# A change to a kernel

A Trainium2 kernel in raw Bass. Each change is traced through the code before it is run; then its result is given, and at the end why.

## The inputs

The reference program's inputs, by name, type and shape:

~~~text
x: float32 [32, 56, 128]
ctx_1024: float32 [32, 1500, 128]
fside_1x16xSxS2_0: float32 [1, 16, 56, 1500]
g_xattn: float32 [2]
g_ffn: float32 [2]
L0_xattn_w_out: float32 [128, 128]
L0_ffn_router_w: float32 [128, 8]
L0_ffn_router_b: float32 [8]
L0_ffn_W1: float32 [8, 128, 64]
L0_ffn_b1: float32 [8, 64]
L0_ffn_W2: float32 [8, 64, 128]
L0_ffn_b2: float32 [8, 128]
L1_xattn_scale_factor: float32 []
L1_ffn_W_router: float32 [128, 8]
L1_ffn_b_router: float32 [8]
L1_ffn_W1: float32 [8, 128, 512]
L1_ffn_b1: float32 [8, 512]
L1_ffn_W2: float32 [8, 512, 128]
L1_ffn_b2: float32 [8, 128]
~~~

## The kernel

This version passes the check below. Parts that the changes do not touch are left out, as marked.

~~~python
from contextlib import ExitStack
import concourse.bass as bass
from concourse import mybir
ACT = mybir.ActivationFunctionType
ALU = mybir.AluOpType
AX = mybir.AxisListType
F32 = mybir.dt.float32
F16 = mybir.dt.float16
P = 128
B, S, D, S2 = 32, 56, 128, 1500
H = 16
HD = D // H
T = B * S
ROWS = H * S
TILES = ROWS // P
KP = 125
KC = S2 // KP
TH = 3
KT = S2 // TH
CT = KC // TH
KE = KP + 1
KTE = CT * KE
GH = 4
NG = H // GH
GR = GH * S
GD = GH * HD
TERMS = 3
STACKED = 16 * TERMS * NG
ST = TERMS * GD
TT = T // P
NQ = 4
TQ = T // NQ
E = 8
F0, F1 = 64, 512
EPS = 1e-5
BANK = 512
RING = 4
HALF = 64
SCALE0 = HD ** -0.5
ROUTE_EXP = 13
ROUTE_STEPS = 18
def pieces(t):
    out, r = [], t * P
    while r < (t + 1) * P:
        g = r // GR
        n = min((g + 1) * GR, (t + 1) * P) - r
        at = r - t * P
        if n < P:
            n = 64 if n >= 64 and at % 64 == 0 else 32
        out.append((g, r, n))
        r += n
    return out
def flamingo(nc, x, ctx_, bias, g_xattn, g_ffn, w_out, r_w0, r_b0, w1_0, b1_0, w2_0, b2_0, scale1,
             r_w1, r_b1, w1_1, b1_1, w2_1, b2_1, ident, ident16, diag4, diag4h, row_q, row_head,
             sel0, sel1, mean_w, centre_w, rank, out):
    with ExitStack() as stack:
        def sb(name, shape, dt=F32):
            return stack.enter_context(nc.sbuf_tensor(name, shape, dt))
        def sem(name):
            return stack.enter_context(nc.semaphore(name))
# ... lines 61 to 83 left out
        id_sb = sb("id_sb", [P, P])
        id16_sb = sb("id16_sb", [P, P], F16)
        diag4_sb = sb("diag4_sb", [P, GH])
        diag4h_sb = sb("diag4h_sb", [P, GH], F16)
        rowq_sb = sb("rowq_sb", [P, TILES, S], F16)
        rowhead_sb = sb("rowhead_sb", [P, TILES, P], F16)
        mean_sb = sb("mean_sb", [P, P])
        centre_sb = sb("centre_sb", [P, P])
        std = sb("std", [P, 2, TT])
        rank_sb = sb("rank_sb", [P, E])
        gates_in = sb("gates_in", [P, 4])
        gates = sb("gates", [P, 4])
        scale_sb = sb("scale_sb", [P, 1])
        eps_sb = sb("eps_sb", [P, 1])
# ... lines 98 to 100 left out
        w20_sb = sb("w20_sb", [P, E // 2, D])
        B1R = E // 2 + E * F1 // P
        b1_rows = sb("b1_rows", [B1R, P])
        b1T = sb("b1T", [P, B1R])
        b10_sb = b1T[:, 0:E // 2]
        b11_sb = b1T[:, E // 2:B1R].rearrange("p (e k) -> p e k", e=E)
        b2_sb = sb("b2_sb", [E, 2, D])
        bias_flat = bias_sb[:, :, :].rearrange("p a n -> p (a n)")
# ... lines 109 to 125 left out
        kst_parts = [kst_f[:, KC * D * i:KC * D * (i + 1)] for i in range(3)]
        kv2 = [[kv[:, 0, :], kv[:, 1, :]], kst_parts[0:2], [kst_parts[2], kvx[:, :]],
               [qst_f[:, 0:KC * D], qst_f[:, KC * D:2 * KC * D]]]
        q2 = sb("q2", [P, 2, 2, HALF])
        o2 = sb("o2", [P, D])
        r2 = sb("r2", [P, 1])
        xin = sc[:, :, :].rearrange("p a n -> p (a n)")[:, 0:T].rearrange("p (i d) -> p i d", d=D)
        ps_s = stack.enter_context(nc.psum_tensor("ps_s", [P, TH, BANK], F32))
        ps_t = stack.enter_context(nc.psum_tensor("ps_t", [P, TH, BANK], F32))
        ps_o = stack.enter_context(nc.psum_tensor("ps_o", [P, BANK], F32))
        ps_m = stack.enter_context(nc.psum_tensor("ps_m", [P, BANK], F32))
        ps_kt = ps_m[:, :].bitcast(F16).rearrange("p (a n) -> p a n", a=2)
        pv_acc = ps_o[:, 0:GR]
        r_acc = ps_o[:, 256:256 + S]
        passed = sem("passed")
        early_in = sem("early_in")
        consts_in = sem("consts_in")
        x_in = sem("x_in")
        bias_in = sem("bias_in")
        xT_raw = sem("xT_raw")
        xT_done = sem("xT_done")
        b1_raw = sem("b1_raw")
        b1_done = sem("b1_done")
        eps_set = sem("eps_set")
        gates_done = sem("gates_done")
        ln_cent = sem("ln_cent")
        ln_sq = sem("ln_sq")
        ln_out = sem("ln_out")
        ln_var = sem("ln_var")
        ln_std = sem("ln_std")
        ln_inv = sem("ln_inv")
        ln_diag = sem("ln_diag")
        ln_spread = sem("ln_spread")
        ln_done = sem("ln_done")
        q_high = sem("q_high")
        q_low = sem("q_low")
# ... lines 162 to 166 left out
        k_low = sem("k_low")
# ... lines 168 to 212 left out
        q2_done = sem("q2_done")
        t2_raw = sem("t2_raw")
        e2_act = sem("e2_act")
        e2_dve = sem("e2_dve")
        scored2 = sem("scored2")
        negmax2 = sem("negmax2")
        probs2 = sem("probs2")
        pv2 = sem("pv2")
        inv2 = sem("inv2")
        normal2 = sem("normal2")
        o2_raw = sem("o2_raw")
        updated2 = sem("updated2")
        out_raw = sem("out_raw")
        out_sb = sem("out_sb")
        stored = sem("stored")
        early = [(id_sb[:, :], ident), (mean_sb[:, :], mean_w), (centre_sb[:, :], centre_w)]
        consts = [
            (id16_sb[:, :], ident16), (diag4_sb[:, :], diag4), (diag4h_sb[0:ST, :], diag4h), (rowq_sb[:, :, :], row_q),
            (rowhead_sb[:, :, :], row_head), (wout_sb[:, :], w_out),
            (gates_in[:, 0:2], g_xattn.partition_broadcast(P)), (gates_in[:, 2:4], g_ffn.partition_broadcast(P)),
            (scale_sb[:, :], scale1.partition_broadcast(P)),
            (rank_sb[:, :], rank),
            (rw_sb[:, 0, :], r_w0), (rw_sb[:, 1, :], r_w1),
            (rb_sb[:, 0, :], r_b0.partition_broadcast(P)), (rb_sb[:, 1, :], r_b1.partition_broadcast(P)),
            (w10_sb[:, :, :], w1_0.rearrange("e d f -> d e f")),
            (w20_sb[:, :, :], w2_0.rearrange("(i e) f d -> (e f) i d", e=2)),
            (b1_rows[0:E // 2, :], b1_0.rearrange("(i e) f -> i (e f)", e=2)),
            (b1_rows[E // 2:B1R, :], b1_1.rearrange("e (k p) -> (e k) p", p=P)),
            (b2_sb[:, 0, :], b2_0), (b2_sb[:, 1, :], b2_1),
        ]
        CONSTS = 16 * len(consts)
        ctx_v = ctx_.rearrange("b (c p) d -> b p c d", p=KP)
        bias_v = bias.rearrange("a h q k -> (a h q) k").rearrange("(t p) k -> p t k", p=P)
        def third(j):
            return slice(CT * D * j, CT * D * (j + 1))
        def transposed(u, t, q):
            if u == 1 and t == 0:
                return ptX[0:KP, CT * P * q:CT * P * (q + 1)].rearrange("p (c r) -> p c r", r=P)
            return ptT[0:KP, :].rearrange("p (c r) -> p c r", r=ROWS)[:, CT * q:CT * (q + 1), P * t:P * (t + 1)]
        def rounds(eng, body, n):
            body(0, 0, 0, 2, first=True)
            with eng.Fori(0, n // RING - 1) as i:
                for d in range(1, RING + 1):
                    body(RING * i + d, d % RING, i + d // RING, 2)
            for left in (2, 1, 0):
                body(n - 1 - left, RING - 1 - left, n // RING - 1, left)
        def ahead(b, w, k, d):
            return b + d, (w + d) % RING, k + (w + d) // RING
        NORM_IN = [(xT_done, NQ), (updated, B), (mixed0, NQ), (updated2, B // 2)]
        def chunk(c):
            return slice(TQ * c, TQ * (c + 1))
        def norm_cols(c):
            return slice(BANK * c, min(BANK * (c + 1), T))
        def centred(c):
            bank = ps_s[:, c, :] if c < TH else ps_t[:, 0, :]
            return bank[:, 0:min(BANK, T - BANK * c)]
        def spread_std(c):
            return (ps_t[:, 1, :], ps_t[:, 2, :], ps_o[:, :], ps_m[:, :])[c][:, 0:min(BANK, T - BANK * c)]
        variances = ps_m[:, BANK - TT:BANK]
        def norm_tensor(pe, r):
            sem_in, n_in = NORM_IN[r]
            pe.wait_ge(sem_in, n_in)
            for c in range(NQ):
                pe.matmul(centred(c), centre_sb[:, :], resid[:, norm_cols(c)], start=True, stop=True).then_inc(ln_cent, 1)
            for i in range(TT):
                if i % 4 == 0:
                    pe.wait_ge(ln_sq, NQ * r + i // 4 + 1)
                last = pe.matmul(variances[:, i:i + 1], sq[:, P * i:P * (i + 1)], mean_sb[:, 0:1], start=True, stop=True)
            last.then_inc(ln_var, 1)
            for c in range(NQ):
                pe.wait_ge(ln_diag, TT * r + min(4 * (c + 1), TT))
                pe.matmul(spread_std(c), mean_sb[:, :], diag[:, norm_cols(c)], start=True, stop=True).then_inc(ln_spread, 1)
        def norm_scalar(act, r):
            for c in range(NQ):
                act.wait_ge(ln_out, NQ * r + c + 1)
                act.activation(sq[:, norm_cols(c)], normed[:, norm_cols(c)], ACT.Square).then_inc(ln_sq, 1)
            act.wait_ge(eps_set, 1)
            act.wait_ge(ln_var, r + 1)
            act.activation(std[:, 0, :], variances, ACT.Sqrt, bias=eps_sb[:, 0:1], scale=1.0 / D ** 2).then_inc(ln_std, 1)
        def norm_vector(dve, r):
# ... lines 293 to 298 left out
            for i in range(TT):
                dve.tensor_scalar(diag[:, P * i:P * (i + 1)], id_sb[:, :], std[:, 1, i:i + 1], None, ALU.mult).then_inc(ln_diag, 1)
            for c in range(NQ):
                dve.wait_ge(ln_out, NQ * r + c + 1)
                dve.wait_ge(ln_spread, NQ * r + c + 1)
                dve.tensor_tensor(normed[:, norm_cols(c)], normed[:, norm_cols(c)], spread_std(c), ALU.mult).then_inc(ln_done, 1)
        def four_tiles(i):
            bank = ps_s[:, i // 4, :] if i < 4 * TH else ps_t[:, 0, :]
            return bank[:, P * (i % 4):P * (i % 4 + 1)]
        def route_tensor(pe, layer):
            pe.wait_ge(ln_done, NQ * (2 * layer + 2))
            for i in range(TT):
                last = pe.matmul(ps_o[:, E * i:E * (i + 1)], normed[:, P * i:P * (i + 1)], rw_sb[:, layer, :], start=True, stop=True)
            last.then_inc(logits, 1)
            pe.wait_ge(routed, layer + 1)
            for i in range(TT):
                last = pe.transpose(four_tiles(i)[0:E, :], rt[2][:, i, :], id_sb[:, :])
            last.then_inc(wT_raw, 1)
        def route_scalar(act, layer):
            act.wait_ge(route_step, ROUTE_STEPS * layer + ROUTE_EXP)
            act.activation(rm[:, 3, :], rm[:, 2, :], ACT.Exp).then_inc(route_exp, 1)
        def route_vector(dve, layer):
            step = [ROUTE_STEPS * layer]
            def link(instruction):
                step[0] += 1
                instruction.then_inc(route_step, 1)
                dve.wait_ge(route_step, step[0])
            def per_token(v):
                return v.unsqueeze(2).broadcast_to([P, TT, E])
            def one_hot(dst, src, top):
                link(dve.tensor_reduce(rm[:, top, :], src[:, :, :], axis=AX.X, op=ALU.max))
                link(dve.tensor_tensor(dst[:, :, :], src[:, :, :], per_token(rm[:, top, :]), ALU.is_equal))
                link(dve.tensor_tensor(dst[:, :, :], dst[:, :, :], rank_sb[:, :].unsqueeze(1).broadcast_to([P, TT, E]), ALU.mult))
                link(dve.tensor_reduce(rm[:, 1, :], dst[:, :, :], axis=AX.X, op=ALU.max))
                link(dve.tensor_tensor(dst[:, :, :], dst[:, :, :], per_token(rm[:, 1, :]), ALU.is_equal))
# ... lines 334 to 355 left out
        PAIRS = E // 2
        def y0_bank(c):
            return (ps_o if c % 2 else ps_m)[:, 0:TQ]
# ... lines 359 to 362 left out
            def output(k):
                c, i = divmod(k, PAIRS)
                if i == 0:
                    if c >= 2:
                        pe.wait_ge(mixed0, c - 1)
                    pe.matmul(y0_bank(c), b2_sb[:, 0, :], wT[:, chunk(c)], start=True, stop=False)
                pe.wait_ge(weighted, k + 1)
                pe.matmul(y0_bank(c), w20_sb[:, i, :], mix[:, 2 + k % 2, :], start=False, stop=i == PAIRS - 1).then_inc(y_part, 1)
# ... lines 371 to 382 left out
        def mixture0_scalar(act):
            route_scalar(act, 0)
            for k in range(NQ * PAIRS):
                act.wait_ge(hidden0, k + 1)
                if k >= 2:
                    act.wait_ge(weighted, k - 1)
                act.activation(mix[:, k % 2, :], ps_s[:, k % 2, 0:TQ], ACT.Gelu, bias=b10_sb[:, k % PAIRS:k % PAIRS + 1]).then_inc(gelu_done, 1)
# ... lines 390 to 404 left out
        def turned_before(p, left):
            return T2 * p + 4 * TH - (2 * TH if left == 0 else 0)
        def act_before(p, left):
            return A2 * p + 4 * (TH - 1) - (2 * (TH - 1) if left == 0 else 0)
        def dve_before(p, left):
            return V2 * p + 4 - (2 if left == 0 else 0)
        def second_attention_sync(sp):
            def load(p, w):
                for u in range(2):
                    sp.dma_start(kv2[w][u][0:KP, :].rearrange("p (c d) -> p c d", d=D),
                                 ctx_v[bass.ds(2 * p + u, 1), :, :, :].rearrange("a p c d -> p (a c) d")).then_inc(ctx2_in[w][u], 16)
            sp.wait_ge(attended, B)
            for dst, src in ((sel0_sb, sel0), (sel1_sb, sel1)):
                sp.dma_start(dst, src).then_inc(late_in, 16)
            for p in range(RING):
                load(p, p)
            for dst, src in ((w11_sb, w1_1.rearrange("e d f -> d e f")),
                             (w21_sb, w2_1.rearrange("e (k p) d -> p e k d", p=P))):
                sp.dma_start(dst, src).then_inc(w1_in, 16)
            with sp.Fori(0, NP2 // RING - 1) as i:
                for d in range(1, RING + 1):
                    p = RING * i + d
                    sp.wait_ge(pv2, p)
                    sp.sem_inc(passed, 1)
                    load(p + RING - 1, (d - 1) % RING)
            for c in range(NQ):
                n = min(4, TT - 4 * c)
                sp.wait_ge(out_sb, c + 1)
                sp.dma_start(out.rearrange("b s d -> (b s) d")[4 * P * c:4 * P * c + P * n, :].rearrange("(i p) d -> p i d", p=P),
                             xin[:, 4 * c:4 * c + n, :]).then_inc(stored, 16)
            sp.wait_ge(stored, 16 * NQ)
        def second_attention_pool(pool):
            pool.wait_ge(ln_done, NQ * 3)
            pool.memset(q2[:, :, :, :], 0.0).then_inc(q2_zero, 1)
            pool.wait_ge(q2_zero, 1)
            def queries(p, r):
                pool.tensor_tensor(q2[:, r, :, 0:S], normed[:, bass.ds(2 * S * p, 2 * S)].rearrange("p (u q) -> p u q", u=2),
                                   scale_sb[:, 0:1].unsqueeze(2).broadcast_to([P, 2, S]), ALU.mult).then_inc(q2_done, 1)
            queries(0, 0)
            queries(1, 1)
            def pair(p, w, k, left, first=False):
                if left > 1:
                    pool.wait_ge(scored2, p + 1)
                    queries(p + 2, w % 2)
            rounds(pool, pair, NP2)
        def second_attention_scalar(act):
            def key_out(r, u, count):
                for j in range(TH - 1):
                    act.wait_ge(t2_raw, count + j + 1)
                    act.activation(k2T[:, r, u, KT * j:KT * (j + 1)], ps_t[:, j, 0:KT], ACT.Copy).then_inc(e2_act, 1)
            def exponent(p, r):
                act.wait_ge(negmax2, p + 1)
                act.activation(sc[:, r, :].rearrange("p (j n) -> p j n", j=TH), ps_s[:, :, 0:KT], ACT.Exp, bias=negmax[:, 0:1],
                               accum_out=rowsum[:, r, 0:1]).then_inc(probs2, 1)
            act.wait_ge(ln_done, NQ * 3)
            for u in range(2):
                key_out(0, u, TH * u)
            exponent(0, 0)
            for u in range(2):
                key_out(1, u, TH * (2 + u))
            def pair(p, w, k, left, first=False):
                before = turned_before(p, left)
                for q in range(TH - 1):
                    act.wait_ge(t2_raw, before + q + 1)
                    act.activation(p2T[0:KP, CT * q:CT * (q + 1), :], ps_t[0:KP, q, :].rearrange("p (c n) -> p c n", n=P),
                                   ACT.Copy).then_inc(e2_act, 1)
                if left > 1:
                    key_out(w % 2, 0, before + TH)
                if left > 0:
                    exponent(p + 1, (w + 1) % 2)
                if left > 1:
                    key_out(w % 2, 1, before + 2 * TH)
            rounds(act, pair, NP2)
        def second_attention_vector(dve):
            def key_out(r, u, count):
                dve.wait_ge(t2_raw, count + TH)
                dve.tensor_copy(k2T[:, r, u, 2 * KT:3 * KT], ps_t[:, 2, 0:KT]).then_inc(e2_dve, 1)
            def maximum(p):
                dve.wait_ge(scored2, p + 1)
                dve.tensor_reduce(negmax[:, 0:1], ps_s[:, :, 0:KT], axis=AX.XY, op=ALU.max, negate=True).then_inc(negmax2, 1)
            def update(p):
                dve.wait_ge(o2_raw, p + 1)
                r = resid[:, bass.ds(2 * S * p, 2 * S)].rearrange("p (u q) -> p u q", u=2)
                dve.scalar_tensor_tensor(out=r, in0=ps_m[:, 0:P].rearrange("p (u q) -> p u q", u=2)[:, :, 0:S],
                                         scalar=gates[:, 1:2], in1=r, op0=ALU.mult, op1=ALU.add).then_inc(updated2, 1)
            for u in range(2):
                key_out(0, u, TH * u)
            maximum(0)
            for u in range(2):
                key_out(1, u, TH * (2 + u))
            def pair(p, w, k, left, first=False):
                before = turned_before(p, left)
                if left > 0:
                    maximum(p + 1)
                dve.wait_ge(t2_raw, before + TH)
                dve.tensor_copy(p2T[0:KP, 2 * CT:3 * CT, :], ps_t[0:KP, 2, :].rearrange("p (c n) -> p c n", n=P)).then_inc(e2_dve, 1)
                if not first:
                    update(p - 1)
                if left > 1:
                    key_out(w % 2, 0, before + TH)
                dve.wait_ge(probs2, p + 1)
                dve.reciprocal(r2[:, 0:1], rowsum[:, w % 2, 0:1]).then_inc(inv2, 1)
                dve.wait_ge(inv2, p + 1)
                dve.wait_ge(pv2, p + 1)
                dve.tensor_scalar(o2[:, :], ps_o[:, 0:D], r2[:, 0:1], None, ALU.mult).then_inc(normal2, 1)
                if left > 1:
                    key_out(w % 2, 1, before + 2 * TH)
            rounds(dve, pair, NP2)
            update(NP2 - 1)
        def second_attention_tensor(pe):
            def bank_free(j, act_count, dve_count):
                if j < TH - 1:
                    pe.wait_ge(e2_act, act_count - (TH - 1) + j + 1)
                else:
                    pe.wait_ge(e2_dve, dve_count)
            def turn_keys(w, k, u, act_count, dve_count):
                pe.wait_ge(ctx2_in[w][u], 16 * (k + 1))
                for j in range(TH):
                    if not isinstance(act_count, int) or act_count > 0:
                        bank_free(j, act_count, dve_count)
                    for c in range(CT):
                        cc = CT * j + c
                        last = pe.transpose(ps_t[:, j, KP * c:KP * (c + 1)], kv2[w][u][0:KP, D * cc:D * (cc + 1)], id_sb[0:KP, 0:KP])
                    last.then_inc(t2_raw, 1)
            def scores(p, r, act_count, dve_count):
                pe.wait_ge(q2_done, p + 1)
                pe.wait_ge(e2_act, act_count)
                pe.wait_ge(e2_dve, dve_count)
                if not isinstance(p, int) or p > 0:
                    pe.wait_ge(probs2, p)
                for j in range(TH):
                    for u in range(2):
                        last = pe.matmul(ps_s[HALF * u:HALF * (u + 1), j, 0:KT], q2[:, r, u, :], k2T[:, r, u, KT * j:KT * (j + 1)],
                                         start=True, stop=True)
                last.then_inc(scored2, 1)
            def turn_output(p):
                pe.wait_ge(normal2, p + 1)
                pe.transpose(ps_m[:, 0:P], o2[:, :], id_sb[:, :]).then_inc(o2_raw, 1)
            pe.wait_ge(ln_done, NQ * 3)
            for u in range(2):
                turn_keys(0, 0, u, (TH - 1) * u, u)
            scores(0, 0, 2 * (TH - 1), 2)
            for u in range(2):
                turn_keys(1, 0, u, (TH - 1) * (2 + u), 2 + u)
            def pair(p, w, k, left, first=False):
                acts, dves = act_before(p, left), dve_before(p, left)
                if left > 0:
                    scores(p + 1, (w + 1) % 2, acts, dves)
                pe.wait_ge(probs2, p + 1)
                for q in range(TH):
                    bank_free(q, acts, dves)
                    for c in range(CT):
                        cc = CT * q + c
                        last = pe.transpose(ps_t[0:KP, q, P * c:P * (c + 1)], sc[:, w % 2, KP * cc:KP * (cc + 1)], id_sb[:, :])
                    last.then_inc(t2_raw, 1)
                if not first:
                    turn_output(p - 1)
                _, w2, k2 = ahead(p, w, k, 2)
                if left > 1:
                    turn_keys(w2, k2, 0, acts + (TH - 1), dves + 1)
                for c in range(KC):
                    if c % CT == 0:
                        q = c // CT
                        if q < TH - 1:
                            pe.wait_ge(e2_act, acts + q + 1)
                        else:
                            pe.wait_ge(e2_dve, dves + 1)
                    for u in range(2):
                        last = pe.matmul(ps_o[HALF * u:HALF * (u + 1), 0:D], p2T[0:KP, c, HALF * u:HALF * (u + 1)],
                                         kv2[w][u][0:KP, D * c:D * (c + 1)], start=c == 0, stop=c == KC - 1)
                last.then_inc(pv2, 1)
                if left > 1:
                    turn_keys(w2, k2, 1, acts + 2 * (TH - 1), dves + 2)
            rounds(pe, pair, NP2)
            turn_output(NP2 - 1)
        FK = F1 // P
        def chunks(eng, body):
            body(0, first=True)
            with eng.Fori(1, NQ) as c:
                body(c)
        def tokens(c):
            return bass.ds(TQ * c, TQ)
        def hidden_bank(f):
            return (ps_s[:, f, 0:TQ] if f < TH else ps_t[:, 0, 0:TQ])
        def y1_bank(e):
            return (ps_o if e % 2 else ps_m)[:, 0:TQ]
        def mixture1_tensor(pe):
            route_tensor(pe, 1)
            pe.wait_ge(wT_done, 2 * NQ)
            pe.wait_ge(w1_in, 32)
            def output(k, e, f):
                if f == 0 and (not isinstance(k, int) or k >= 2):
                    pe.wait_ge(y_mul, k - 1)
                pe.wait_ge(hid_dve if f % 2 else hid_act, FK // 2 * k + f // 2 + 1)
                last = pe.matmul(y1_bank(e), w21_sb[:, e, f, :], mix[:, FK * (e % 2) + f, :], start=f == 0, stop=f == FK - 1)
                if f == FK - 1:
                    last.then_inc(y_done, 1)
            def body(c, first=False):
                for e in range(E):
                    k = E * c + e
                    start = first and e == 0
                    for f in range(FK):
                        if not start:
# ... lines 608 to 624 left out
            for i in range(TT):
                last = pe.transpose(four_tiles(i), resid[:, P * i:P * (i + 1)], id_sb[:, :])
                if i % 4 == 3 or i == TT - 1:
                    last.then_inc(out_raw, 1)
        def mixture1_scalar(act):
            route_scalar(act, 1)
            def body(c, first=False):
                for e in range(E):
                    k = E * c + e
                    for f in range(0, FK, 2):
                        act.wait_ge(hidden1, FK * k + f + 1)
                        if not isinstance(k, int) or k >= 2:
                            act.wait_ge(y_done, k - 1)
                        act.activation(mix[:, FK * (e % 2) + f, :], hidden_bank(f), ACT.Relu, bias=b11_sb[:, e, f:f + 1]).then_inc(hid_act, 1)
                    act.wait_ge(spread1, k + 1)
                    if not isinstance(k, int) or k >= 2:
                        act.wait_ge(y_mul, k - 1)
                    act.activation(mix[:, 2 * FK + e % 2, :], ps_t[:, 1, 0:TQ], ACT.Copy).then_inc(spread_out, 1)
            chunks(act, body)
        def mixture1_vector(dve):
            route_vector(dve, 1)
            prod, total = mix[:, 2 * FK + 2, :], mix[:, 2 * FK + 3, :]
            def weigh(k, e):
                dve.wait_ge(y_done, k + 1)
                dve.wait_ge(spread_out, k + 1)
                if not isinstance(k, int) or k >= 1:
                    dve.wait_ge(y_add, k)
                dve.tensor_tensor(prod, y1_bank(e), mix[:, 2 * FK + e % 2, :], ALU.mult).then_inc(y_mul, 1)
                dve.wait_ge(y_mul, k + 1)
                dve.tensor_tensor(total, total, prod, ALU.add).then_inc(y_add, 1)
            def finish(c):
                dve.wait_ge(y_add, E * (c + 1))
                r = resid[:, tokens(c)]
                dve.scalar_tensor_tensor(out=r, in0=total, scalar=gates[:, 3:4], in1=r, op0=ALU.mult, op1=ALU.add).then_inc(mixed1, 1)
            def body(c, first=False):
                for e in range(E):
                    k = E * c + e
                    for f in range(1, FK, 2):
                        dve.wait_ge(hidden1, FK * k + f + 1)
                        if not isinstance(k, int) or k >= 2:
                            dve.wait_ge(y_done, k - 1)
                        dve.tensor_scalar(mix[:, FK * (e % 2) + f, :], hidden_bank(f), b11_sb[:, e, f:f + 1], 0.0,
                                          ALU.add, ALU.max).then_inc(hid_dve, 1)
                    if not (first and e == 0):
                        weigh(k - 1, (e - 1) % E)
                    if e == 0:
                        if not first:
                            finish(c - 1)
                            dve.wait_ge(mixed1, c)
                        dve.wait_ge(b2_sum, c + 1)
                        dve.tensor_copy(total, ps_t[:, 2, 0:TQ]).then_inc(acc_set, 1)
                        dve.wait_ge(acc_set, c + 1)
            chunks(dve, body)
            weigh(E * NQ - 1, E - 1)
            finish(NQ - 1)
            for c in range(NQ):
                n = min(4, TT - 4 * c)
                dve.wait_ge(out_raw, c + 1)
                bank = ps_s[:, c, :] if c < TH else ps_t[:, 0, :]
                dve.tensor_copy(xin[:, 4 * c:4 * c + n, :].rearrange("p i d -> p (i d)"), bank[:, 0:P * n]).then_inc(out_sb, 1)
        block = stack.enter_context(nc.Block())
        def batches(eng, batch):
            rounds(eng, batch, B)
        @block.sync
        def _(sp):
            def load_keys(b, w):
                sp.dma_start(ring[w][0:KP, :].rearrange("p (c d) -> p c d", d=D),
                             ctx_v[bass.ds(b, 1), :, :, :].rearrange("a p c d -> p (a c) d")).then_inc(keys_in[w], 16)
            def stack_keys(b, u):
                sp.wait_ge(kt_done, TH * (b + 1))
                if not isinstance(b, int) or b > 1:
                    if not isinstance(b, int):
                        sp.sem_inc(passed, 1)
                    sp.wait_ge(scored, TH * TILES * (b - 1))
                for term, half in enumerate((0, 0, 1)):
                    for g in range(NG):
                        sp.dma_start(kst[GD * term:GD * (term + 1), u, KTE * TH * g:KTE * TH * (g + 1)],
                                     kT16[GD * g:GD * (g + 1), half, :]).then_inc(kst_in, 16)
            for dst, src in early:
                sp.dma_start(dst, src).then_inc(early_in, 16)
            sp.dma_start(xin, x.rearrange("b s d -> (b s) d").rearrange("(i p) d -> p i d", p=P)).then_inc(x_in, 16)
            load_keys(0, 0)
            for dst, src in consts:
                sp.dma_start(dst, src).then_inc(consts_in, 16)
            sp.dma_start(bias_sb[:, :, :], bias_v).then_inc(bias_in, 16)
            load_keys(1, 1)
            load_keys(2, 2)
            stack_keys(0, 0)
            for term, half, ready in ((0, h16, q_high), (2, h16, q_high), (1, l16, q_low)):
                sp.wait_ge(ready, 1)
                for g in range(NG):
                    sp.dma_start(qst[GD * term:GD * (term + 1), g, :], half[GD * g:GD * (g + 1), :]).then_inc(qst_in, 16)
            load_keys(3, 3)
            stack_keys(1, 1)
            def batch(b, w, k, left):
                sp.wait_ge(values_used, b)
                if left == 2:
                    if not isinstance(b, int):
                        sp.sem_inc(passed, 1)
                    load_keys(b + RING - 1, (w - 1) % RING)
                stack_keys(b + 1, (w + 1) % 2)
            with sp.Fori(0, B // RING - 1) as i:
                for d in range(1, RING + 1):
                    batch(RING * i + d, d % RING, i, 2)
            stack_keys(B - 2, 0)
            stack_keys(B - 1, 1)
            second_attention_sync(sp)
        @block.gpsimd
        def _(pool):
            def low(b, w, j):
                pool.wait_ge(k_high, TH * b + j + 1)
                s = third(j)
                pool.tensor_tensor(k16[0:KP, 1, s], ring[w][0:KP, s], k16[0:KP, 0, s], ALU.subtract).then_inc(k_low, 1)
            def queries(b, u, first=False):
                if not first:
                    pool.wait_ge(scored, TH * TILES * (b - 1))
                for g in range(NG):
                    dst = qbd[0:ST, u, GR * g:GR * (g + 1)].rearrange("p (h q) -> p h q", h=GH)
                    q = qst[0:ST, g, bass.ds(S * b, S)].unsqueeze(1).broadcast_to([ST, GH, S])
                    m = diag4h_sb[0:ST, :].unsqueeze(2).broadcast_to([ST, GH, S])
                    done = pool.tensor_tensor(dst, q, m, ALU.mult)
                done.then_inc(q_ready, 1)
            def row_sums(b, u, first=False):
                pool.wait_ge(probs, TILES * (b + 1))
                if not first:
                    pool.wait_ge(attended, b)
                pool.sem_inc(passed, 1)
                pool.tensor_copy(rs16[:, 0, :], rowsum[:, u, :]).then_inc(rs_part, 1)
                pool.wait_ge(rs_part, 2 * b + 1)
                pool.tensor_tensor(rs16[:, 1, :], rowsum[:, u, :], rs16[:, 0, :], ALU.subtract).then_inc(rs_part, 1)
                pool.wait_ge(rs_part, 2 * b + 2)
                for half in range(2):
                    r = rs16[:, half, :].unsqueeze(2).broadcast_to([P, TILES, S])
                    done = pool.tensor_tensor(rsel[:, half, :, :], rowq_sb[:, :, :], r, ALU.mult)
                done.then_inc(rsel_done, 1)
            for j in range(TH):
                low(0, 0, j)
            pool.wait_ge(consts_in, CONSTS)
            pool.wait_ge(qst_in, STACKED)
            queries(0, 0, first=True)
            for j in range(TH):
                low(1, 1, j)
            def batch(b, w, k, left, first=False):
                u = w % 2
                if left > 0:
                    queries(b + 1, 1 - u, first=first)
                if left > 1:
                    for j in range(TH):
                        low(b + 2, (w + 2) % RING, j)
                row_sums(b, u, first=first)
            batches(pool, batch)
            second_attention_pool(pool)
        @block.scalar
        def _(act):
            def keys_out(b, j):
                act.wait_ge(kt_raw, TH * b + j + 1)
                if not isinstance(b, int) or b > 0:
                    act.wait_ge(kst_in, STACKED * b)
                act.activation(kT16[:, :, KTE * j:KTE * (j + 1)], ps_kt[:, :, 0:KTE], ACT.Copy).then_inc(kt_done, 1)
            act.wait_ge(consts_in, CONSTS)
            act.activation(gates[:, :], gates_in[:, :], ACT.Tanh).then_inc(gates_done, 1)
            for j in range(TH):
                keys_out(0, j)
            norm_scalar(act, 0)
            act.wait_ge(ln_done, NQ)
            act.activation(h16, normed[:, :], ACT.Copy).then_inc(q_high, 1)
            def evacuate(n, u, t, q):
                act.wait_ge(t_raw, TH * n + q + 1)
                act.activation(transposed(u, t, q),
                               ps_t[0:KP, q, :].rearrange("p (c r) -> p c r", r=P), ACT.Copy).then_inc(t_act, 1)
            def exponent(n, s, t, u):
                act.wait_ge(negmaxed, n + 1)
                act.activation(sc[:, s, :], sc[:, s, :], ACT.Exp, bias=negmax[:, s:s + 1],
                               accum_out=rowsum[:, u, t:t + 1]).then_inc(probs, 1)
            def batch(b, w, k, left, first=False):
                u = w % 2
                for t in range(TILES):
                    n = TILES * b + t
                    if t == TILES - 1 and left > 0 and not first:
                        act.wait_ge(rsel_done, b)
                    before = (n - 1, u if t > 0 else 1 - u, (t - 1) % TILES)
                    if not (first and t == 0):
                        evacuate(*before, 0)
                    exponent(n, (u + t) % 2, t, u)
                    if not (first and t == 0):
                        evacuate(*before, 1)
                    if t == 0 and left > 0:
                        keys_out(b + 1, 2)
                    if t >= TILES - 2 and left > 1:
                        keys_out(b + 2, t - (TILES - 2))
            for j in range(2):
                keys_out(1, j)
            batches(act, batch)
            evacuate(TILES * B - 1, 1, TILES - 1, 0)
            evacuate(TILES * B - 1, 1, TILES - 1, 1)
            norm_scalar(act, 1)
            mixture0_scalar(act)
            norm_scalar(act, 2)
            second_attention_scalar(act)
            norm_scalar(act, 3)
            mixture1_scalar(act)
        @block.vector
        def _(dve):
            dve.memset(eps_sb[:, :], EPS / D ** 2).then_inc(eps_set, 1)
            dve.memset(k16[96:P, :, :], 0.0).then_inc(k_zero, 1)
            for c in range(NQ):
                n = min(4, TT - 4 * c)
                dve.wait_ge(xT_raw, c + 1)
                src = (ps_s[:, c, :] if c < TH else ps_t[:, 0, :])[:, 0:P * n]
                dve.tensor_copy(resid[:, 4 * P * c:4 * P * c + P * n], src).then_inc(xT_done, 1)
            dve.wait_ge(b1_raw, 1)
            dve.tensor_copy(b1T[:, :], ps_o[:, 0:B1R]).then_inc(b1_done, 1)
            def high(b, w, k, j):
                dve.wait_ge(keys_in[w], 16 * (k + 1))
                if not isinstance(b, int) or b > 0:
                    dve.wait_ge(kt_raw, TH * (b - 1) + j + 1)
                dve.tensor_copy(k16[0:KP, 0, third(j)], ring[w][0:KP, third(j)]).then_inc(k_high, 1)
            dve.wait_ge(k_zero, 1)
            for j in range(TH):
                high(0, 0, 0, j)
            norm_vector(dve, 0)
            dve.wait_ge(ln_done, NQ)
            dve.wait_ge(q_high, 1)
            dve.tensor_tensor(l16, normed[:, :], h16, ALU.subtract).then_inc(q_low, 1)
            def bias_max(n, s, u, t, start=False):
                for j in range(TH):
                    if j == TH - 1 and not start:
                        evacuate(n - 2, u if t > 1 else 1 - u, (t - 2) % TILES)
                    dve.wait_ge(scored, TH * n + j + 1)
                    if not isinstance(n, int) or n >= 2:
                        dve.wait_ge(t_raw, TH * (n - 2) + j + 1)
                    dve.sem_inc(passed, 1)
                    dve.tensor_tensor_reduce(
                        out=sc[:, s, KT * j:KT * (j + 1)], in0=ps_s[:, j, 0:KT], in1=bias_sb[:, t, KT * j:KT * (j + 1)],
                        scale=SCALE0, scalar=-3.0e38, op0=ALU.add, op1=ALU.max,
                        accum_out=mx[:, s, j:j + 1]).then_inc(biased, 1)
                dve.wait_ge(biased, TH * (n + 1))
                dve.tensor_reduce(negmax[:, s:s + 1], mx[:, s, :], axis=AX.X, op=ALU.max,
                                  negate=True).then_inc(negmaxed, 1)
            def evacuate(n, u, t):
                dve.wait_ge(t_raw, TH * (n + 1))
                dve.tensor_copy(transposed(u, t, 2),
                                ps_t[0:KP, 2, :].rearrange("p (c r) -> p c r", r=P)).then_inc(t_dve, 1)
            def combine(b):
                dve.wait_ge(attended, b + 1)
                m = diag4_sb[:, :].unsqueeze(2).broadcast_to([P, GH, S])
                dve.tensor_tensor(o_mask[:, :, :], pv_acc.rearrange("p (h q) -> p h q", h=GH), m, ALU.mult).then_inc(comb_step, 1)
                dve.reciprocal(r_inv[:, :], r_acc).then_inc(comb_step, 1)
                dve.wait_ge(comb_step, 3 * b + 1)
                dve.tensor_reduce(o_sum[:, :], o_mask[:, :, :].rearrange("p h q -> p q h"), axis=AX.X, op=ALU.add
                                  ).then_inc(comb_step, 1)
                dve.wait_ge(comb_step, 3 * b + 3)
                dve.tensor_tensor(comb[:, :], o_sum[:, :], r_inv[:, :], ALU.mult).then_inc(combined, 1)
            def update(b):
                dve.wait_ge(projected, b + 1)
                r = resid[:, bass.ds(S * b, S)]
                dve.scalar_tensor_tensor(out=r, in0=ps_m[:, 0:S], scalar=gates[:, 0:1], in1=r,
                                         op0=ALU.mult, op1=ALU.add).then_inc(updated, 1)
            for j in range(TH):
                high(1, 1, 0, j)
            dve.wait_ge(bias_in, 16)
            dve.wait_ge(gates_done, 1)
            def batch(b, w, k, left, first=False):
                u = w % 2
                for t in range(TILES):
                    n = TILES * b + t
                    bias_max(n, (u + t) % 2, u, t, start=first and t < 2)
                    if not first and t == 3:
                        combine(b - 1)
                    if not first and t == 4:
                        update(b - 1)
                    if left > 1 and t == 1:
                        for j in range(TH):
                            high(*ahead(b, w, k, 2), j)
            batches(dve, batch)
            evacuate(TILES * B - 2, 1, TILES - 2)
            evacuate(TILES * B - 1, 1, TILES - 1)
            combine(B - 1)
            update(B - 1)
            norm_vector(dve, 1)
            mixture0_vector(dve)
            norm_vector(dve, 2)
            second_attention_vector(dve)
            norm_vector(dve, 3)
            mixture1_vector(dve)
        @block.tensor
        def _(pe):
            pe.wait_ge(early_in, 16 * len(early))
            pe.wait_ge(x_in, 16)
            for i in range(TT):
                c = i // 4
                dst = (ps_s[:, c, :] if c < TH else ps_t[:, 0, :])[:, P * (i % 4):P * (i % 4 + 1)]
                last = pe.transpose(dst, xin[:, i, :], id_sb[:, :])
                if i % 4 == 3 or i == TT - 1:
                    last.then_inc(xT_raw, 1)
            pe.wait_ge(consts_in, CONSTS)
            pe.transpose(ps_o[:, 0:B1R], b1_rows[:, :], id_sb[0:B1R, 0:B1R]).then_inc(b1_raw, 1)
            pe.wait_ge(b1_done, 1)
            def keys(b, j):
                pe.wait_ge(k_low, TH * b + j + 1)
                if isinstance(b, int) and b == 0:
                    if j > 0:
                        pe.wait_ge(kt_done, j)
                else:
                    pe.wait_ge(kt_done, TH * b + j)
                if j == 0 and (not isinstance(b, int) or b > 2):
                    pe.wait_ge(updated, b - 2)
                for half in range(2):
                    for c in range(CT):
                        cc = CT * j + c
                        last = pe.transpose(ps_kt[:, half, KE * c:KE * (c + 1)],
                                            k16[0:KE, half, D * cc:D * (cc + 1)], id16_sb[0:KE, 0:KE])
                last.then_inc(kt_raw, 1)
            for j in range(TH):
                keys(0, j)
            pe.wait_ge(kt_done, TH)
            norm_tensor(pe, 0)
            def scores(b, u, n, t, j):
                if t == 0 and j == 0:
                    pe.wait_ge(q_ready, b + 1)
                    pe.wait_ge(kst_in, STACKED * (b + 1))
                if not isinstance(n, int) or n > 0:
                    pe.wait_ge(biased, TH * (n - 1) + j + 1)
                for g, r, m in pieces(t):
                    at = r - P * t
                    stack_ = kst[0:ST, u, KTE * (TH * g + j):KTE * (TH * g + j + 1)].rearrange("p (c k) -> p c k", k=KE)
                    last = pe.matmul(ps_s[at:at + m, j, 0:KT], qbd[0:ST, u, r:r + m], stack_[:, :, 0:KP],
                                     start=True, stop=True)
                last.then_inc(scored, 1)
            def transposes(n, s, q):
                if q == 0:
                    pe.wait_ge(probs, n + 1)
                if not isinstance(n, int) or n > 0:
                    if q < 2:
                        pe.wait_ge(t_act, 2 * (n - 1) + q + 1)
                    else:
                        pe.wait_ge(t_dve, n)
                for c in range(CT):
                    cc = CT * q + c
                    last = pe.transpose(ps_t[0:KP, q, P * c:P * (c + 1)], sc[:, s, KP * cc:KP * (cc + 1)], id_sb[:, :])
                last.then_inc(t_raw, 1)
            def attend(b, w, q):
                if q == 0:
                    pe.wait_ge(t_act, 2 * TILES * (b + 1))
                if q == TH - 1:
                    pe.wait_ge(t_dve, TILES * (b + 1))
                for c in range(CT * q, CT * (q + 1)):
                    for g in range(NG):
                        values = ring[w][0:KP, D * c + GD * g:D * c + GD * (g + 1)]
                        done = 0
                        if w % 2 == 1 and g == 0:
                            pe.matmul(ps_o[0:GD, 0:P], values, ptX[0:KP, P * c:P * (c + 1)], start=c == 0, stop=False)
                            done = P
                        last = pe.matmul(ps_o[GD * g:GD * (g + 1), done:GR], values,
                                         ptT[0:KP, ROWS * c + GR * g + done:ROWS * c + GR * (g + 1)],
                                         start=c == 0 and done == 0, stop=c == KC - 1)
                if q == TH - 1:
                    last.then_inc(values_used, 1)
            def spread_sums(b):
                pe.wait_ge(rsel_done, b + 1)
                for t in range(TILES):
                    for half in range(2):
                        last = pe.matmul(r_acc, rowhead_sb[:, t, :], rsel[:, half, t, :],
                                         start=t == 0 and half == 0, stop=t == TILES - 1 and half == 1)
                last.then_inc(attended, 1)
            def project(b):
                pe.wait_ge(combined, b + 1)
                if not isinstance(b, int) or b < B - 1:
                    pe.wait_ge(kt_done, TH * (b + 3) if not isinstance(b, int) or b < B - 2 else TH * B)
                pe.matmul(ps_m[:, 0:S], wout_sb[:, :], comb[:, :], start=True, stop=True).then_inc(projected, 1)
# ... lines 995 to 1035 left out
_INS = ["x", "ctx_1024", "fside_1x16xSxS2_0", "g_xattn", "g_ffn", "L0_xattn_w_out", "L0_ffn_router_w",
# ... lines 1037 to 1056 left out
def kernel(**inputs):
# ... lines 1058 to 1063 left out
    for name in _INS:
# ... lines 1065 to 1068 left out
        args.append(nc.dram_tensor(f"in_{name}_dram", a.shape, _mybir.dt.from_np(a.dtype), kind="ExternalInput").ap())
    for name, a in _constants().items():
        arrays[f"const_{name}_dram"] = a
        args.append(nc.dram_tensor(f"const_{name}_dram", a.shape, _mybir.dt.from_np(a.dtype), kind="ExternalInput").ap())
    args.append(nc.dram_tensor("out_dram", (B, S, D), _mybir.dt.float32, kind="ExternalOutput").ap())
# ... lines 1074 to 1077 left out
~~~

## The check

Each version is built for the chip and then run in the instruction-level simulator with its race detector on. The run must end, and the outputs must be finite and agree with the reference within bounds. A version can fail by a data race, a semaphore race, a deadlock, NaN or inf, wrong values, a read of memory that it has not written, or a refusal by the build. The simulator fills memory that was never written with NaN and refuses most reads of bytes that still belong to an earlier tile.

## Change 1, to the kernel above

~~~diff
--- before.py
+++ after.py
@@ -138,6 +138,7 @@
         pv_acc = ps_o[:, 0:GR]
         r_acc = ps_o[:, 256:256 + S]
         passed = sem("passed")
+        ident_in = sem("ident_in")
         early_in = sem("early_in")
         consts_in = sem("consts_in")
         x_in = sem("x_in")
@@ -225,9 +226,9 @@
         out_raw = sem("out_raw")
         out_sb = sem("out_sb")
         stored = sem("stored")
-        early = [(id_sb[:, :], ident), (mean_sb[:, :], mean_w), (centre_sb[:, :], centre_w)]
+        early = [(centre_sb[:, :], centre_w), (id16_sb[:, :], ident16), (mean_sb[:, :], mean_w)]
         consts = [
-            (id16_sb[:, :], ident16), (diag4_sb[:, :], diag4), (diag4h_sb[0:ST, :], diag4h), (rowq_sb[:, :, :], row_q),
+            (diag4_sb[:, :], diag4), (diag4h_sb[0:ST, :], diag4h), (rowq_sb[:, :, :], row_q),
             (rowhead_sb[:, :, :], row_head), (wout_sb[:, :], w_out),
             (gates_in[:, 0:2], g_xattn.partition_broadcast(P)), (gates_in[:, 2:4], g_ffn.partition_broadcast(P)),
             (scale_sb[:, :], scale1.partition_broadcast(P)),
@@ -269,11 +270,14 @@
         def spread_std(c):
             return (ps_t[:, 1, :], ps_t[:, 2, :], ps_o[:, :], ps_m[:, :])[c][:, 0:min(BANK, T - BANK * c)]
         variances = ps_m[:, BANK - TT:BANK]
-        def norm_tensor(pe, r):
+        def centre_tensor(pe, r):
             sem_in, n_in = NORM_IN[r]
             pe.wait_ge(sem_in, n_in)
             for c in range(NQ):
                 pe.matmul(centred(c), centre_sb[:, :], resid[:, norm_cols(c)], start=True, stop=True).then_inc(ln_cent, 1)
+        def norm_tensor(pe, r):
+            if r > 0:
+                centre_tensor(pe, r)
             for i in range(TT):
                 if i % 4 == 0:
                     pe.wait_ge(ln_sq, NQ * r + i // 4 + 1)
@@ -502,13 +506,12 @@
                     update(p - 1)
                 if left > 1:
                     key_out(w % 2, 0, before + TH)
+                    key_out(w % 2, 1, before + 2 * TH)
                 dve.wait_ge(probs2, p + 1)
                 dve.reciprocal(r2[:, 0:1], rowsum[:, w % 2, 0:1]).then_inc(inv2, 1)
                 dve.wait_ge(inv2, p + 1)
                 dve.wait_ge(pv2, p + 1)
                 dve.tensor_scalar(o2[:, :], ps_o[:, 0:D], r2[:, 0:1], None, ALU.mult).then_inc(normal2, 1)
-                if left > 1:
-                    key_out(w % 2, 1, before + 2 * TH)
             rounds(dve, pair, NP2)
             update(NP2 - 1)
         def second_attention_tensor(pe):
@@ -563,6 +566,8 @@
                 if left > 1:
                     turn_keys(w2, k2, 0, acts + (TH - 1), dves + 1)
                 for c in range(KC):
+                    if c == 2 * CT and left > 1:
+                        turn_keys(w2, k2, 1, acts + 2 * (TH - 1), dves + 2)
                     if c % CT == 0:
                         q = c // CT
                         if q < TH - 1:
@@ -573,8 +578,6 @@
                         last = pe.matmul(ps_o[HALF * u:HALF * (u + 1), 0:D], p2T[0:KP, c, HALF * u:HALF * (u + 1)],
                                          kv2[w][u][0:KP, D * c:D * (c + 1)], start=c == 0, stop=c == KC - 1)
                 last.then_inc(pv2, 1)
-                if left > 1:
-                    turn_keys(w2, k2, 1, acts + 2 * (TH - 1), dves + 2)
             rounds(pe, pair, NP2)
             turn_output(NP2 - 1)
         FK = F1 // P
@@ -700,10 +703,11 @@
                     for g in range(NG):
                         sp.dma_start(kst[GD * term:GD * (term + 1), u, KTE * TH * g:KTE * TH * (g + 1)],
                                      kT16[GD * g:GD * (g + 1), half, :]).then_inc(kst_in, 16)
+            sp.dma_start(id_sb[:, :], ident).then_inc(ident_in, 16)
+            sp.dma_start(xin, x.rearrange("b s d -> (b s) d").rearrange("(i p) d -> p i d", p=P)).then_inc(x_in, 16)
+            load_keys(0, 0)
             for dst, src in early:
                 sp.dma_start(dst, src).then_inc(early_in, 16)
-            sp.dma_start(xin, x.rearrange("b s d -> (b s) d").rearrange("(i p) d -> p i d", p=P)).then_inc(x_in, 16)
-            load_keys(0, 0)
             for dst, src in consts:
                 sp.dma_start(dst, src).then_inc(consts_in, 16)
             sp.dma_start(bias_sb[:, :, :], bias_v).then_inc(bias_in, 16)
@@ -781,13 +785,13 @@
                 if not isinstance(b, int) or b > 0:
                     act.wait_ge(kst_in, STACKED * b)
                 act.activation(kT16[:, :, KTE * j:KTE * (j + 1)], ps_kt[:, :, 0:KTE], ACT.Copy).then_inc(kt_done, 1)
-            act.wait_ge(consts_in, CONSTS)
-            act.activation(gates[:, :], gates_in[:, :], ACT.Tanh).then_inc(gates_done, 1)
             for j in range(TH):
                 keys_out(0, j)
             norm_scalar(act, 0)
             act.wait_ge(ln_done, NQ)
             act.activation(h16, normed[:, :], ACT.Copy).then_inc(q_high, 1)
+            act.wait_ge(consts_in, CONSTS)
+            act.activation(gates[:, :], gates_in[:, :], ACT.Tanh).then_inc(gates_done, 1)
             def evacuate(n, u, t, q):
                 act.wait_ge(t_raw, TH * n + q + 1)
                 act.activation(transposed(u, t, q),
@@ -832,8 +836,6 @@
                 dve.wait_ge(xT_raw, c + 1)
                 src = (ps_s[:, c, :] if c < TH else ps_t[:, 0, :])[:, 0:P * n]
                 dve.tensor_copy(resid[:, 4 * P * c:4 * P * c + P * n], src).then_inc(xT_done, 1)
-            dve.wait_ge(b1_raw, 1)
-            dve.tensor_copy(b1T[:, :], ps_o[:, 0:B1R]).then_inc(b1_done, 1)
             def high(b, w, k, j):
                 dve.wait_ge(keys_in[w], 16 * (k + 1))
                 if not isinstance(b, int) or b > 0:
@@ -846,6 +848,8 @@
             dve.wait_ge(ln_done, NQ)
             dve.wait_ge(q_high, 1)
             dve.tensor_tensor(l16, normed[:, :], h16, ALU.subtract).then_inc(q_low, 1)
+            dve.wait_ge(b1_raw, 1)
+            dve.tensor_copy(b1T[:, :], ps_o[:, 0:B1R]).then_inc(b1_done, 1)
             def bias_max(n, s, u, t, start=False):
                 for j in range(TH):
                     if j == TH - 1 and not start:
@@ -909,7 +913,7 @@
             mixture1_vector(dve)
         @block.tensor
         def _(pe):
-            pe.wait_ge(early_in, 16 * len(early))
+            pe.wait_ge(ident_in, 16)
             pe.wait_ge(x_in, 16)
             for i in range(TT):
                 c = i // 4
@@ -917,9 +921,8 @@
                 last = pe.transpose(dst, xin[:, i, :], id_sb[:, :])
                 if i % 4 == 3 or i == TT - 1:
                     last.then_inc(xT_raw, 1)
-            pe.wait_ge(consts_in, CONSTS)
-            pe.transpose(ps_o[:, 0:B1R], b1_rows[:, :], id_sb[0:B1R, 0:B1R]).then_inc(b1_raw, 1)
-            pe.wait_ge(b1_done, 1)
+            pe.wait_ge(early_in, 16 * len(early))
+            centre_tensor(pe, 0)
             def keys(b, j):
                 pe.wait_ge(k_low, TH * b + j + 1)
                 if isinstance(b, int) and b == 0:
@@ -939,6 +942,9 @@
                 keys(0, j)
             pe.wait_ge(kt_done, TH)
             norm_tensor(pe, 0)
+            pe.wait_ge(consts_in, CONSTS)
+            pe.wait_ge(ln_done, NQ)
+            pe.transpose(ps_o[:, 0:B1R], b1_rows[:, :], id_sb[0:B1R, 0:B1R]).then_inc(b1_raw, 1)
             def scores(b, u, n, t, j):
                 if t == 0 and j == 0:
                     pe.wait_ge(q_ready, b + 1)
~~~

### Trace

1. The hunks in order, without judgement.
- New semaphore `ident_in`.
- `early` becomes centre, id16, mean. id16 leaves `consts`.
- `norm_tensor` splits. `centre_tensor` holds the centring matmuls (ps_s banks 0 to 2, ps_t bank 0, `ln_cent`), and `norm_tensor` calls it for r > 0.
- DVE `pair`: `key_out(...,1)` moves ahead of the `probs2` and `pv2` waits (k2T, ps_t bank 2, `e2_dve`).
- PE `pair`: `turn_keys(...,1)` moves before PV chunk c = 2*CT = 8 (ps_t, `t2_raw`).
- SP: id_sb, x and keys 0 load before `early`.
- ACT: the `consts_in` wait and the Tanh move after h16.
- DVE: the `b1T` copy moves after l16.
- PE: the first wait becomes `ident_in`. `early_in` and `centre_tensor(pe, 0)` come before keys. The b1 transpose into ps_o moves after `norm_tensor(pe, 0)`, and the `b1_done` wait is gone.

2. Semaphores and constants. The early list has 3 entries, so `early_in` reaches 48 and PE waits `16 * len(early)` = 48. `CONSTS = 16 * len(consts)` shrinks with the list. `ident_in` gets one increment of 16 and one wait for 16. Every count matches its total.

3. Who orders id_sb, id16_sb, mean_sb and centre_sb? PE waits `ident_in` before its transposes. DVE reads id_sb in the `diag` products, and its old cover through `b1_raw` is gone. It still waits `xT_raw` >= c + 1, raised by transposes issued after PE's `ident_in` wait, so the load is ordered first. The visible uses of id16, centre and mean are on PE after `early_in` 48. These loads are covered.

4. Early centring on PE: can it overwrite transposed x in ps_s? `centre_tensor(pe, 0)` waits `NORM_IN[0]` = (xT_done, 4). All four DVE copies have then read ps_s banks 0 to 2 and ps_t bank 0 and written resid. Keys then write ps_kt, which is ps_m, a different bank. `variances` also lies in ps_m, but `pe.wait_ge(kt_done, TH)` still stands before `norm_tensor`. The spread banks ps_t 1 and 2, ps_o and ps_m follow `ln_diag` and that same wait. No bank is shared unordered.

5. DVE normalisation may now overlap keys of batch 0 on Pool, PE and ACT. Does its scratch alias k16, kT16 or ring? The scratch declarations and the head of `norm_vector` are left out. DVE issues `high(0, 0, 0, j)` before `norm_vector`, and k16 rows 96 up must stay zero for the whole run. kT16 is read by `stack_keys(0, 0)` DMAs that already overlapped the norm. ring[0] must survive for `attend`, while ring 1 and 2 were already loading. ring[3] still loads after `q_low`. The printed uses leave no aliasing candidate newly exposed.

6. Norm 0 may now also overlap the consts DMAs. Constants needed later could not share bytes with norm scratch, because norm 0 formerly ran after they landed and would have destroyed them. The ones consumed before norm, gates_in and b1_rows, have their own `sb` tensors. ACT reads gates_in after the moved `consts_in` wait. DVE reads gates in `update`, behind `dve.wait_ge(gates_done, 1)`. diag4_sb on DVE is covered by `gates_done` and `b1_raw`, both after `consts_in`.

7. Does the b1 transpose collide in ps_o? B1R = 4 + 32 = 36, columns 0 to 35. PE waits `ln_done` >= 4, so DVE has finished reading `spread_std(2)` in ps_o. The source b1_rows is behind `consts_in`, and id_sb[0:36,0:36] matches 36 input rows. The write is ordered.

8. Nobody now waits on `b1_done`. What stops PE's next ps_o write, `attend(0, ...)` or another batch 0 accumulation, from meeting DVE's read? DVE copies b1T before any `bias_max`. PE `attend` cannot finish preparing without probs, which need `negmaxed` from a later DVE operation, and it waits `t_act` >= 2*TILES. The Trainium skill's VectorE page says an unheld next op can start before the previous one is finished, but its TensorE page calls DVE strict FIFO. Does a later increment cover the earlier read? `bias_max` raises `biased` and DVE waits `biased` >= 3 before its reduce, so many completed operations lie between. Passing code uses this shape: `update(p-1)` reads ps_m and PE's `turn_output(p)` writes ps_m after `normal2`, raised by a later DVE instruction. The same chain orders b1T for ACT's much later Gelu bias. It leaves slight uncertainty about how the detector treats the write.

9. Startup deadlock? PE: x, centre, keys, norm, then `consts_in` and `ln_done`. DVE: `ln_done` is raised inside norm, then it waits `q_high`, then `b1_raw`. ACT raises `q_high` before waiting on consts. SP issues all consts before its first wait, `kt_done` 3, which ACT serves without consts. Each wait has an earlier producer; no cycle.

10. Second attention, moved `turn_keys` u = 1. In steady pair p, with A = act_before and V = dve_before, ACT raises A+1, A+2 (p2T), A+3, A+4 (keys u0), A+5, A+6 (keys u1). DVE raises V+1 (p2T), V+2, V+3. `turn_keys(..., acts + 4, dves + 2)` waits A+3, A+4 and V+2. None depends on `pv2`. ACT's u0 evacuation follows p2T, and DVE's V+2 follows `update(p - 1)`, whose `turn_output` PE issued earlier. PE continues.

11. Moved DVE `key_out(...,1)` waits `t2_raw` >= before + 9, met by transposes now issued before `pv2`. Had only one side moved there would be a cycle; both moved. ACT's key u1 sits behind `exponent(p+1)`, whose maximum DVE does at the start of the pair. First trip p = 0: A = 8, V = 4, waits 11, 12 and 6. A middle trip p = 5 shifts all by 30 and 15. With left 1 or 0 neither call runs, and the last pair's bases subtract 6, 4 and 2 as before.

12. Data of that move. k2T[:, w % 2, 1] was last read by scores(p), issued on PE before these transposes. kv2[w2] is two pairs ahead, guarded by `ctx2_in` >= 16*(k2+1); its load needs only `pv2` of pair p-2. The transposes target ps_t, not ps_o, so the open PV accumulation keeps its bits. Chunks 8 to 11 read p2T already evacuated by DVE at V+1. ps_o reuse next pair follows `turn_output(p)` on `normal2`. o2 and r2 remain ordered through `o2_raw`.

13. No fault emerges. The riskiest access is the b1T copy from ps_o without a `b1_done` wait, closed by DVE's position before `bias_max` and PE's waits on `t_act` and `t_dve`. Hidden scratch aliases are the remaining exposure. The forecast is a pass.

Verdict before the run: it passes the check (chance of passing: 85 in 100).

### Result

The version passed the check.

## Why change 1 passed

A near version failed with a data race:

~~~text
RaceCondition: Single-core race (core 0)
READ(id16_sb) without proper synchronization with prior op WRITE(id16_sb) that updates consts_in to 16, but this READ only waited on consts_in >= 0. The prior op is SDMA packets on HWDGE queue of SP (qSPDynamicHW) engines 0,1,2,3,4,5,6,7,8,9,10,11,12,13,14,15 (#5 on engine 0).
Prior Instruction I-57 :  SP DMACopy out=[dt.float16@id16_sb_set:[[128, 128], [1, 128]]] in=[dt.float16@const_ident16_dram_set:[[128, 128], [1, 128]]] queue=qSPDynamicHW mode=Copy oob_is_err=True cce_op=AluOpType.bypass single_packet=False ant_dge_precooked=True  update:S[consts_in]+=16
[cut]
~~~

From that version to this one:

~~~diff
--- before.py
+++ after.py
@@ -139,4 +139,5 @@
         r_acc = ps_o[:, 256:256 + S]
         passed = sem("passed")
+        ident_in = sem("ident_in")
         early_in = sem("early_in")
         consts_in = sem("consts_in")
@@ -226,7 +227,7 @@
         out_sb = sem("out_sb")
         stored = sem("stored")
-        early = [(id_sb[:, :], ident), (mean_sb[:, :], mean_w), (centre_sb[:, :], centre_w)]
+        early = [(centre_sb[:, :], centre_w), (id16_sb[:, :], ident16), (mean_sb[:, :], mean_w)]
         consts = [
-            (id16_sb[:, :], ident16), (diag4_sb[:, :], diag4), (diag4h_sb[0:ST, :], diag4h), (rowq_sb[:, :, :], row_q),
+            (diag4_sb[:, :], diag4), (diag4h_sb[0:ST, :], diag4h), (rowq_sb[:, :, :], row_q),
             (rowhead_sb[:, :, :], row_head), (wout_sb[:, :], w_out),
             (gates_in[:, 0:2], g_xattn.partition_broadcast(P)), (gates_in[:, 2:4], g_ffn.partition_broadcast(P)),
@@ -703,8 +704,9 @@
                         sp.dma_start(kst[GD * term:GD * (term + 1), u, KTE * TH * g:KTE * TH * (g + 1)],
                                      kT16[GD * g:GD * (g + 1), half, :]).then_inc(kst_in, 16)
+            sp.dma_start(id_sb[:, :], ident).then_inc(ident_in, 16)
+            sp.dma_start(xin, x.rearrange("b s d -> (b s) d").rearrange("(i p) d -> p i d", p=P)).then_inc(x_in, 16)
+            load_keys(0, 0)
             for dst, src in early:
                 sp.dma_start(dst, src).then_inc(early_in, 16)
-            sp.dma_start(xin, x.rearrange("b s d -> (b s) d").rearrange("(i p) d -> p i d", p=P)).then_inc(x_in, 16)
-            load_keys(0, 0)
             for dst, src in consts:
                 sp.dma_start(dst, src).then_inc(consts_in, 16)
@@ -912,5 +914,5 @@
         @block.tensor
         def _(pe):
-            pe.wait_ge(early_in, 16 * len(early))
+            pe.wait_ge(ident_in, 16)
             pe.wait_ge(x_in, 16)
             for i in range(TT):
@@ -920,4 +922,5 @@
                 if i % 4 == 3 or i == TT - 1:
                     last.then_inc(xT_raw, 1)
+            pe.wait_ge(early_in, 16 * len(early))
             centre_tensor(pe, 0)
             def keys(b, j):
~~~

The change moves PE's `pe.wait_ge(consts_in, CONSTS)` from before `keys(0, j)` to after `norm_tensor(pe, 0)`. The key transposes read `id16_sb[0:KE, 0:KE]`, and the removed wait used to protect that read.

The near version still loaded `id16_sb` as the first entry of `consts`. Its message reports a read of `id16_sb` that "only waited on consts_in >= 0", with the SP DMACopy I-57 as the prior write. The reading instruction is cut off, so it is likely a transpose in `keys(0, j)`.

Here `(id16_sb[:, :], ident16)` stands in `early`. PE runs `pe.wait_ge(early_in, 16 * len(early))`, which is 48, before `centre_tensor(pe, 0)` and the keys. The three loads raise `early_in` to exactly 48, so the wait covers all of them. `CONSTS` falls from 320 to 304 with its list. `id_sb` has its own load, and `pe.wait_ge(ident_in, 16)` precedes the first transpose.

The deciding rule comes from the message and from the Trainium skill's DMA page: a wait for the full increment of the DMA that writes an operand, made by the consumer or by an engine it is ordered after, orders the consumer's read. Waiting only on loads issued before that DMA does not order it.

The dropped `b1_done` wait is covered by DVE order: the `b1T` copy precedes every `bias_max`, whose results PE needs before `attend(0, ...)` writes `ps_o`.

On a chip. No chip run of this version is shown, and a pass in the simulator leaves that open.

The trace in hindsight. The forecast was right. Step 3 decided it: the visible uses of id16, centre and mean come after `early_in` 48. It did not name the key transposes or the removed `consts_in` wait that had protected them.

Step 5 is false in "k16 rows 96 up must stay zero for the whole run". `high` and `low` write rows 0 to 124, and only row 125 is a zero row that the transposes read.

Step 11 is false in "Had only one side moved there would be a cycle". PE's `turn_keys(w2, k2, 1, ...)` waits only for its load on `ctx2_in`, for `e2_act` up to `acts + 4` and for `e2_dve` at `dves + 2`, and DVE raises that last count in `key_out(w % 2, 0, ...)`, before either place of the u = 1 copy. With only the DVE copy moved, PE would still reach `pv2` and then the transposes. With only the transposes moved, PE would still reach `pv2` without the u = 1 copy.

Steps 5 and 6 partly rest on scratch declarations and a `norm_vector` head that are left out. Steps 10 and 11 use a stride of 6 and 3 per pair without the printed `A2` and `V2`, though the increments per pair bear them out.

The result settles, for the simulator only, step 8's doubt about `ps_o` and the hidden aliases.

To carry over. When a broad wait on a group of loads moves later, list every operand read in the gap, identity matrices included. For each one, find an earlier wait whose full count includes its own DMA.
